# A change to a kernel

A Trainium2 kernel in raw Bass. Each change is traced through the code before it is run; then its result is given, and at the end why.

## The inputs

From the reference program:

~~~python
kernel_name = 'mk_gnn_resnorm_d2_gnn_r8_30dd6c'
~~~

The reference program's inputs, by name, type and shape:

~~~text
x: float32 [6250, 128]
src: int32 [106250]
dst: int32 [106250]
edge_attr_3: float32 [106250, 3]
edge_type_4: int32 [106250]
edge_weight: float32 [106250]
L0_gnn_W_up0: float32 [32, 32]
L0_gnn_W_up1: float32 [32, 32]
L0_gnn_mlp_w0: float32 [8, 64]
L0_gnn_mlp_b0: float32 [64]
L0_gnn_mlp_w1: float32 [64, 64]
L0_gnn_mlp_b1: float32 [64]
L0_gnn_mlp_w2: float32 [64, 128]
L0_gnn_mlp_b2: float32 [128]
L0_gnn_W_out0: float32 [64, 32]
L0_gnn_W_out1: float32 [64, 32]
L1_gnn_W1: float32 [4, 256, 128]
L1_gnn_b1: float32 [4, 128]
L1_gnn_W2: float32 [4, 128, 128]
L1_gnn_b2: float32 [4, 128]
L1_gnn_attn_w: float32 [4, 256]
L1_gnn_attn_b: float32 [4]
L1_gnn_w_ih: float32 [384, 128]
L1_gnn_w_hh: float32 [384, 128]
L1_gnn_b_ih: float32 [384]
L1_gnn_b_hh: float32 [384]
L1_gnn_ln_gamma: float32 [128]
L1_gnn_ln_beta: float32 [128]
~~~

## The kernel

This version passes the check below. Parts that the changes do not touch are left out, as marked.

~~~python
import concourse.bass as bass
from concourse import mybir
from concourse.alu_op_type import AluOpType as ALU
from contextlib import ExitStack
P = 128
N = 6250
E = 106250
H = 128
MUL = 32
NB = 8
T = 4
WIN = 32
TPS = 8
PPS = TPS // 2
STEPS = -(-E // (P * TPS))
TILES = STEPS * TPS
LTILES = TILES + 2 * TPS
NT = -(-N // P)
NP = NT * P
NACC = NP + 16
GRP = 7
NG = NT // GRP
PW = H + 1
HID = 64
ECH = 16
SPC = STEPS // (ECH // 2)
HALF = P * TPS // 2
# ... lines 28 to 33 left out
def spread(ap, at, n):
    ap = ap.unsqueeze(at)
    shape = list(ap.shape)
    shape[at] = n
    return ap.to_broadcast(shape)
class Own:
    def __init__(self, eng, sem):
        self.eng, self.sem, self.n = eng, sem, 0
    def did(self, ins):
        self.n += 1
        ins.then_inc(self.sem, 1)
        return self.n
    def then(self, ins):
        self.eng.wait_ge(self.sem, self.did(ins))
class Mem:
    def __init__(self, nc, ctx):
        self.nc, self.ctx = nc, ctx
    def sb(self, name, shape, dt=f32):
        return self.ctx.enter_context(self.nc.sbuf_tensor(name, shape, dt))
    def ps(self, name, shape, dt=f32):
        return self.ctx.enter_context(self.nc.psum_tensor(name, shape, dt))
    def sem(self, name):
        return self.ctx.enter_context(self.nc.semaphore(name))
    def sems(self, name, n):
        return [self.sem(f"{name}{k}") for k in range(n)]
def build(nc, a, out):
    top = ExitStack()
    with top:
# ... lines 62 to 68 stand in the diff
            dloc=m.sb("dloc", [P, LTILES]),
            typef=m.sb("typef", [P, LTILES]),
            left=m.sb("left", [P, LTILES]),
            start=m.sb("start", [1, LTILES // 2], i32),
            n_left=m.sb("n_left", [1, 1], i32),
# ... lines 74 to 80 stand in the diff
            x1=nc.dram_tensor("x1_d", [NP, H], f32).ap(),
            p_tab=nc.dram_tensor("p_tab_d", [NP * T, PW], f32).ap(),
            q_tab=nc.dram_tensor("q_tab_d", [NACC * T, PW], f32).ap(),
        )
        with ExitStack() as layer0:
            w = layer0_weights(nc, Mem(nc, layer0))
# ... lines 87 to 92 stand in the diff
        leftover1(nc, k, dram)
        update(nc, a, k, dram, out)
def layer0_weights(nc, m):
# ... lines 96 to 103 stand in the diff
    own.then(e.tensor_copy(hi, src))
    own.then(e.tensor_tensor(rest, src, hi, ALU.subtract))
    own.then(e.tensor_copy(mid, rest))
    own.then(e.tensor_tensor(rest, rest, mid, ALU.subtract))
    own.then(e.tensor_copy(lo, rest))
def prepare(nc, a, k, dram, w):
    with ExitStack() as ctx:
        m = Mem(nc, ctx)
        acc = k["acc"]
        cols = SPC * HALF
        emb, mask = acc[:, 0:cols], acc[:, cols:2 * cols]
        vec = acc[:, 2 * cols:2 * cols + 3 * TILES].rearrange("p (t c) -> p t c", c=3)
# ... lines 116 to 133 left out
        ld_edge, ld_len, ld_vec, ld_w, ld_up, ld_x, ld_b2 = (m.sem(n) for n in (
            "ld_edge", "ld_len", "ld_vec", "ld_w", "ld_up", "ld_x", "ld_b2"))
        clear_ok, up_clear, w_clear, tab_free, gate = (m.sem(n) for n in (
            "clear_ok", "up_clear", "w_clear", "tab_free", "gate"))
        v_own, s_own, g_own = (m.sem(n) for n in ("v_own", "s_own", "g_own"))
        clip_ok, exp_ok, emb_ok, norm_ok, root_ok, hits_ok, count_ok, idx_ok, split_ok = (m.sem(n) for n in (
            "clip_ok", "exp_ok", "emb_ok", "norm_ok", "root_ok", "hits_ok", "count_ok", "idx_ok", "split_ok"))
        emb_st, stored, tr_ok, xt_ok, mm_ok, tab_ok, tab_st = (m.sem(n) for n in (
            "emb_st", "stored", "tr_ok", "xt_ok", "mm_ok", "tab_ok", "tab_st"))
        with nc.Block() as block:
            @block.sync
            def _(e):
                for q in range(ECH):
                    e.dma_start(emb[NB * q:NB * q + NB, :],
                                a["length"][q:q + 1, :].to_broadcast([NB, cols])).then_inc(ld_len, 16)
# ... lines 149 to 153 left out
                e.dma_start(vec, a["vec"]).then_inc(ld_vec, 16)
                e.wait_ge(emb_ok, 1)
                for g in range(ECH // 2):
                    e.dma_start(dram["emb"][SPC * g:SPC * g + SPC].rearrange("s r n -> r s n"),
# ... lines 158 to 172 stand in the diff
                e.wait_ge(up_clear, 1)
                e.dma_start(w_up[0:MUL, 0:MUL], a["W_up0"]).then_inc(ld_up, 16)
# ... lines 175 to 186 stand in the diff
                e.wait_ge(clip_ok, 1)
                e.activation(emb, emb, ACT.Square, bias=centre[:], scale=float(NB - 1)).then_inc(s_own, 1)
                e.wait_ge(s_own, 1)
                e.activation(emb, emb, ACT.Exp, scale=-0.5).then_inc(exp_ok, 1)
                e.wait_ge(norm_ok, 1)
                e.activation(norm2[:], norm2[:], ACT.Sqrt).then_inc(root_ok, 1)
                with e.Fori(0, NG) as g:
# ... lines 194 to 197 left out
                e.wait_ge(ld_w, 16 * 10)
            @block.gpsimd
            def _(e):
# ... lines 201 to 204 left out
                                         fill=1.0, base=0, pattern=[[-1, P]], channel_multiplier=1))
                own.then(e.iota(centre_i[:], pattern=[[0, 1]], base=0, channel_multiplier=1))
                e.iota(k["iota"][:], pattern=[[1, T * P]], base=0, channel_multiplier=0,
# ... lines 208 to 213 stand in the diff
                e.sem_inc(tab_free, 1)
                with e.Fori(0, NG) as g:
                    e.wait_ge(tr_ok, g + 1)
                    e.sem_inc(gate, 1)
                    e.dma_start(x_in[:], x_g[:, bass.ds(g * GRP, GRP), :]).then_inc(ld_x, 16)
                    e.wait_ge(tab_ok, g + 1)
                    e.sem_inc(gate, 1)
                    e.dma_start(node0_g[:, bass.ds(g * GRP, GRP), :], tab[:]).then_inc(tab_st, 16)
                    e.wait_ge(tab_st, g * 16 + 16)
                    e.sem_inc(tab_free, 1)
            @block.vector
            def _(e):
# ... lines 226 to 229 left out
                e.wait_ge(ld_len, 16 * ECH)
                own.did(e.tensor_scalar(mask, emb, 1.0, float(NB) ** 0.5, ALU.is_le, ALU.mult))
                e.wait_ge(v_own, own.n)
                e.tensor_scalar(emb, emb, 0.0, 1.0, ALU.max, ALU.min).then_inc(clip_ok, 1)
# ... lines 234 to 244 left out
                own.then(e.tensor_tensor(k["dloc"][:].rearrange(pairs, t=2), dstf[:].rearrange(pairs, t=2),
                                         spread(startf[:], 2, 2), ALU.subtract))
# ... lines 247 to 249 left out
                own.then(e.tensor_scalar(hit[:], k["dloc"][:], 0.0, None, ALU.is_ge))
                own.then(e.scalar_tensor_tensor(hit[:], k["dloc"][:], float(WIN), hit[:], ALU.is_lt, ALU.mult))
# ... lines 252 to 293 left out
def run_starts(e, k, j, regs):
    e.load(regs, k["start"][0:1, bass.ds(j * PPS, PPS)])
    return [e.snap(r, min_val=0, max_val=N) for r in regs]
def gather_loop(e, idx, idx_in, table, buf, landed, used, gate):
    with e.Fori(0, STEPS // 2) as i:
        for h in range(2):
            e.wait_ge(idx_in[h], i * 16 + 16)
            e.sem_inc(gate, 1)
            e.wait_ge(used, i * 2 + (h + 1))
            e.sem_inc(gate, 1)
            for t in range(TPS):
                e.indirect_dma_start(
# ... lines 306 to 330 stand in the diff
        idx = m.sb("idx0", [P, 2, TPS], u32)
# ... lines 332 to 345 stand in the diff
            def _(e):
                for h in range(2):
                    e.dma_start(idx[:, h, :], src_v[:, h * TPS:(h + 1) * TPS]).then_inc(idx_in[h], 16)
                    e.dma_start(emb[:, h, :], dram["emb"][h]).then_inc(emb_in[h], 16)
                with e.Fori(0, STEPS // 2) as i:
                    for h in range(2):
                        e.wait_ge(h1_mm, i * 2 + (h + 1))
                        e.dma_start(emb[:, h, :], dram["emb"][bass.ds(i * 2 + (h + 2), 1)]
                                    .rearrange("s r n -> (s r) n")).then_inc(emb_in[h], 16)
# ... lines 355 to 362 stand in the diff
                gather_loop(e, idx, idx_in, dram["node0"], gx, landed, used, gate)
            @block.scalar
            def _(e):
# ... lines 366 to 426 stand in the diff
    def length(self, plan):
        return sum(x[0] * self.length(x[1]) if isinstance(x[0], int) else 1 for x in plan)
    def emit(self, e, name, plan, done=0, index=()):
        for x in plan:
            if isinstance(x[0], int):
                count, body = x
                size = self.length(body)
                with e.Fori(0, count) as r:
                    self.emit(e, name, body, r * size + done, (*index, r))
                done = done + count * size
            else:
                who, work = x
                if who == name:
                    e.wait_ge(self.turn, done + 1)
                    e.sem_inc(self.gate, 1)
                    work(e, index).then_inc(self.turn, 1)
                done = done + 1
def run_if_left(nc, k, m, layer, plan):
    turns = Turns(m.sem("turn"), m.sem("turn_gate"))
    with nc.Block() as block:
        def part(name):
            def run(e):
                flag = e.alloc_register(f"left{layer}_{name}")
                e.load([flag], k["n_left"][0:1, 0:1])
                with e.If_ne(flag, 0):
                    if name == "sync":
                        e.sem_inc(turns.turn, 1)
# ... lines 454 to 458 left out
def arrived(e, sem, value, turn_nop):
    e.wait_ge(sem, value)
    e.sem_inc(turn_nop, 1)
    return e.nop()
def gather_all(e, idx, table, buf, sem):
    for t in range(TPS):
        e.indirect_dma_start(out=buf[:, t, :], out_offset=None, in_=table,
                             in_offset=bass.IndirectOffsetOnAxis(ap=idx[:, t:t + 1], axis=0)).then_inc(sem, 16)
def leftover0(nc, a, k, dram, w):
# ... lines 468 to 480 stand in the diff
            e.dma_start(idx[:], src_v[:, bass.ds(j * TPS, TPS)]).then_inc(in_l, 16)
            return arrived(e, in_l, j * 32 + 32, nop)
        def gather(e, index):
            gather_all(e, idx, dram["node0"], gx, gather_l)
# ... lines 485 to 504 stand in the diff
            e.tensor_scalar(at_node[:], at_node[:], float(P), None, ALU.subtract)
            return e.tensor_tensor(at, at, ps_a[:], ALU.add)
        run_if_left(nc, k, m, 0, [(STEPS, [
            ("sync", load), ("gpsimd", gather),
            ("tensor", lambda e, _: layer0_mlp1(e, w, emb[:], ps_h)),
            ("scalar", lambda e, _: e.activation(h1[:], ps_h[:], ACT.Silu, bias=w["b0"][:])),
# ... lines 511 to 518 stand in the diff
        m = Mem(nc, ctx)
        idx, idx_q = m.sb("idx_r", [P, TPS], u32), m.sb("idx_rq", [P, TPS], u32)
        gp, gq = m.sb("gp_r", [P, TPS, PW]), m.sb("gq_r", [P, TPS, PW])
        hid, score = m.sb("hid_r", [P, TPS, H]), m.sb("score_r", [P, TPS])
        sc_t = m.sb("sc_tr", [P, TPS, T])
        hot, hot_n = m.sb("hot_r", [P, TPS, T * P]), m.sb("hot_nr", [P, TPS, P])
        at_key, at_node = m.sb("at_key", [P, TPS]), m.sb("at_node_r", [P, TPS])
        ps_g, ps_s = m.ps("ps_gr", [P, T * P]), m.ps("ps_sr", [T, P])
        in_r, gather_r, nop = m.sem("in_r"), m.sem("gather_r"), m.sem("nop_r")
        def load(e, index):
            j, = index
            cols = bass.ds(j * TPS, TPS)
            e.dma_start(idx[:], dram["p_idx"][:, cols]).then_inc(in_r, 16)
            e.dma_start(idx_q[:], dram["q_idx"][:, cols]).then_inc(in_r, 16)
# ... lines 533 to 537 left out
        def add_rows(e, index):
            cols = bass.ds(index[0] * TPS, TPS)
            e.tensor_copy(at_node[:], k["left"][:, cols])
            e.scalar_tensor_tensor(at_key[:], k["left"][:, cols], float(T), k["typef"][:, cols], ALU.mult, ALU.add)
            e.tensor_tensor(sc_t[:], spread(k["iota"][:, 0:T], 1, TPS), spread(k["typef"][:, cols], 2, T),
                            ALU.is_equal)
# ... lines 544 to 548 left out
        def match(e, index):
            e.tensor_tensor(hot_n[:], spread(k["iota"][:, 0:P], 1, TPS), spread(at_node[:], 2, P), ALU.is_equal)
            return e.tensor_tensor(hot[:], spread(k["iota"][:], 1, TPS), spread(at_key[:], 2, T * P), ALU.is_equal)
        def sums(e, index):
# ... lines 553 to 557 left out
        def add(e, index):
            at = k["acc"][:, bass.ds(index[1] * (T * P), T * P)]
# ... lines 560 to 564 left out
        run_if_left(nc, k, m, 1, [(STEPS, [
            ("sync", load), ("gpsimd", gather), ("vector", add_rows),
            ("scalar", lambda e, _: e.activation(score[:], gp[:, :, H], ACT.Sigmoid)),
            ("vector", lambda e, _: e.tensor_tensor(sc_t[:], sc_t[:], spread(score[:], 2, T), ALU.mult)),
            ("scalar", hidden),
            (NT, [("vector", match), ("tensor", sums), ("vector", add)]),
        ])])
def between(nc, a, k, dram):
    with ExitStack() as ctx:
# ... lines 574 to 580 stand in the diff
        o_t, x1_t = m.sb("o_t", [P, GRP * P]), m.sb("x1_t", [P, GRP * P])
        p_buf, q_buf = m.sb("p_buf", [P, GRP, T * PW]), m.sb("q_buf", [P, GRP, T * PW])
        stats, mv, rstd = m.sb("stats", [P, GRP, 6]), m.sb("mv", [P, GRP, 2]), m.sb("rstd", [P, GRP])
        ps_o, ps_t = m.ps("ps_o", [P, 2, 512]), m.ps("ps_t1", [P, 8, P])
        ps_p, ps_q = m.ps("ps_p", [P, 2, 512]), m.ps("ps_q", [P, 2, 512])
        ld_w, w_clear, w_ok, own_s, x_ld, x_used, o_mm, o_ok, t_mm, sum_ok, var_ok, root_ok, x1_ok = (
            m.sem(n + "_b") for n in ("ld_w", "w_clear", "w_ok", "own", "x_ld", "x_used", "o_mm", "o_ok", "t_mm",
                                      "sum_ok", "var_ok", "root_ok", "x1_ok"))
        gate = m.sem("gate_b")
        t1_mm, t1_ok, p_mm, q_mm, p_ok, q_ok, x1_st, p_st, q_st, z_st = (
            m.sem(n + "_b") for n in ("t1_mm", "t1_ok", "p_mm", "q_mm", "p_ok", "q_ok", "x1_st", "p_st", "q_st", "z_st"))
        x_g = a["x"].rearrange("(t p) f -> p t f", p=P)
        x1_g = dram["x1"].rearrange("(t p) f -> p t f", p=P)
        p_g = dram["p_tab"].rearrange("(t p y) f -> p t (y f)", p=P, y=T)
        q_g = dram["q_tab"][0:NP * T, :].rearrange("(t p y) f -> p t (y f)", p=P, y=T)
        with nc.Block() as block:
            @block.sync
# ... lines 598 to 606 stand in the diff
                                .rearrange("t i o -> i t o")).then_inc(ld_w, 16)
                e.dma_start(bias_q[:, :, 0:H], spread(a["b1"], 0, P)).then_inc(ld_w, 16)
                e.dma_start(att_b[:], a["attn_b"].to_broadcast([P, T])).then_inc(ld_w, 16)
                pad = (NACC - NP) * T
                e.dma_start(dram["q_tab"][NP * T:NACC * T, :], k["zero"][0:pad, 0:PW]).then_inc(z_st, 16)
                for s in (p_st, q_st):
                    e.sem_inc(s, 16)
                with e.Fori(0, NG) as g:
                    rows = bass.ds(g * GRP, GRP)
                    e.wait_ge(x_used, g + 1)
                    e.dma_start(x_in[:], x_g[:, rows, :]).then_inc(x_ld, 16)
                    e.wait_ge(x1_ok, g + 1)
                    e.dma_start(x1_g[:, rows, :], x1[:]).then_inc(x1_st, 16)
                    e.wait_ge(p_ok, g * GRP + GRP)
                    e.dma_start(p_g[:, rows, :], p_buf[:]).then_inc(p_st, 16)
                    e.wait_ge(q_ok, g * GRP + GRP)
                    e.dma_start(q_g[:, rows, :], q_buf[:]).then_inc(q_st, 16)
# ... lines 624 to 626 left out
            def _(e):
                e.memset(w_out[:], 0.0).then_inc(w_clear, 1)
            @block.scalar
            def _(e):
                with e.Fori(0, NG) as g:
# ... lines 632 to 637 left out
                    e.activation(x1_t[:].rearrange("p (t n) -> p t n", t=GRP), ps_t[:, 0:GRP, :], ACT.Copy)\
                        .then_inc(t1_ok, 1)
                    for t in range(GRP):
                        e.wait_ge(p_mm, g * GRP + (t + 1))
                        if t == 0:
                            e.wait_ge(p_st, g * 16 + 16)
                        e.activation(p_buf[:, t, :].rearrange("p (b n) -> p b n", b=2), ps_p[:, :, 0:2 * PW],
# ... lines 645 to 659 stand in the diff
                        last = e.transpose(ps_t[:, t, :], o_t[:, t * P:(t + 1) * P], k["ident"][:])
                    last.then_inc(t_mm, 1)
# ... lines 662 to 666 left out
                    for t in range(GRP):
                        lhs = x1_t[:, t * P:(t + 1) * P]
                        for wt, ps, mm, ok in ((wp, ps_p, p_mm, p_ok), (wq, ps_q, q_mm, q_ok)):
                            if t:
                                e.wait_ge(ok, g * GRP + t)
                            for b in range(2):
                                last = e.matmul(ps[:, b, 0:2 * PW], lhs, wt[:, 2 * PW * b:2 * PW * (b + 1)],
# ... lines 674 to 676 left out
            def _(e):
                own = Own(e, own_s)
                e.wait_ge(ld_w, 16 * 14)
                e.wait_ge(w_clear, 1)
# ... lines 681 to 689 stand in the diff
                e.sem_inc(x_used, 1)
                bias = bias_q[:].rearrange("p t n -> p (t n)")
                with e.Fori(0, NG) as g:
                    e.wait_ge(t_mm, g + 1)
                    e.wait_ge(x_ld, g * 16 + 16)
                    e.scalar_tensor_tensor(x1[:], ps_t[:, 0:GRP, :], 1.0 / ((2 * MUL) ** 0.5 * 16.0), x_in[:],
                                           ALU.mult, ALU.add).then_inc(sum_ok, 1)
                    e.wait_ge(sum_ok, g * 4 + 1)
                    e.sem_inc(x_used, 1)
# ... lines 699 to 701 left out
                    for t in range(GRP):
# ... lines 703 to 705 left out
                        e.tensor_tensor(q_buf[:, t, :].rearrange("p (b n) -> p b n", b=2), ps_q[:, :, 0:2 * PW],
                                        bias.rearrange("p (b n) -> p b n", b=2), ALU.add).then_inc(q_ok, 1)
def norm_stats(e, x, stats, mv, rstd, own, at, var_ok, gate):
    for t in range(GRP):
        last = e.bn_stats(stats[:, t, :], x[:, t, :])
# ... lines 711 to 714 left out
        last = e.bn_aggr(mv[:, t, :], stats[:, t, :])
# ... lines 716 to 722 left out
        last = e.tensor_scalar(out[:, t, :], x[:, t, :], mv[:, t, 0:1], rstd[:, t:t + 1],
                               ALU.subtract, ALU.mult)
    return last
def clear_sums(nc, k):
    with ExitStack() as ctx:
        with nc.Block() as block:
            half = T * NACC // 2
# ... lines 730 to 736 left out
def edges1(nc, k, dram):
    with ExitStack() as ctx:
        m = Mem(nc, ctx)
        QT = TPS // 2
# ... lines 741 to 743 left out
        hot = m.sb("hot1", [P, 2, TPS, P])
# ... lines 745 to 755 left out
        idx_in, win_in, landed = m.sems("idx_in1", 2), m.sems("win_in", 2), m.sems("landed1", 2)
        used, gate, hot_ok, x_mm, x_ok, e_mm, pre_ok, score_ok, hid_ok, sc_ok, sum_mm, acc_own, acc_own2 = (
            m.sem(n + "_1") for n in ("used", "gate", "hot_ok", "x_mm", "x_ok", "e_mm", "pre_ok", "score_ok",
                                      "hid_ok", "sc_ok", "sum_mm", "acc_own", "acc_own2"))
        with nc.Block() as block:
            @block.sync
            def _(e):
                regs = start_registers(e, "window")
# ... lines 764 to 783 left out
            def _(e):
                with e.Fori(0, STEPS) as j:
# ... lines 786 to 788 left out
                    for q in range(2):
# ... lines 790 to 792 left out
                        for t in range(QT):
                            last = e.activation(hid[:, q, t, :], pre[:, q, t, 0:H], ACT.Relu,
                                                scale=score[:, q, t:t + 1])
# ... lines 796 to 828 left out
            def _(e):
                def one_hot(j, h):
                    tiles = bass.ds(j * TPS, TPS) if not isinstance(j, int) else slice(j * TPS, (j + 1) * TPS)
                    e.tensor_tensor(hot_n[:, h], spread(k["iota"][:, 0:WIN], 1, TPS),
                                    spread(k["dloc"][:, tiles], 2, WIN), ALU.is_equal)
                    e.tensor_tensor(hot_t[:, h], spread(k["iota"][:, 0:T], 1, TPS),
                                    spread(k["typef"][:, tiles], 2, T), ALU.is_equal)
                    e.tensor_tensor(hot[:, h], spread(k["iota"][:, 0:P], 1, TPS),
                                    spread(k["key"][:, tiles], 2, P), ALU.is_equal).then_inc(hot_ok, 1)
                regs = start_registers(e, "sum1")
# ... lines 839 to 870 left out
def update(nc, a, k, dram, out):
    with ExitStack() as ctx:
        m = Mem(nc, ctx)
        half_n = GRP * P // 2
        w2, b2 = m.sb("w2_1", [P, T, H]), m.sb("b2_1", [T, H])
# ... lines 876 to 878 left out
        bias, ones = m.sb("bias_g", [6, 4 * H], bf16), m.sb("ones_g", [6, P], bf16)
# ... lines 880 to 884 left out
        ps_t, ps_a = m.ps("ps_tu", [P, 8, P]), m.ps("ps_au", [P, 2, 512])
        ps_u = m.ps("ps_u", [P, 4, 512])
        ld_w, clear_b, own_s, split_ok, b_mv, x_ld, x_used, t_mm, t_ok, a_mm, a_ok, u_mm = (
            m.sem(n + "_u") for n in ("ld_w", "clear_b", "own", "split_ok", "b_mv", "x_ld", "x_used", "t_mm",
                                      "t_ok", "a_mm", "a_ok", "u_mm"))
        gate = m.sem("gate_u")
# ... lines 891 to 895 left out
        with nc.Block() as block:
            @block.sync
            def _(e):
# ... lines 899 to 913 left out
                with e.Fori(0, NG) as g:
                    rows = bass.ds(g * GRP, GRP)
# ... lines 916 to 938 left out
            def _(e):
                acc = k["acc"][:].rearrange("p (n t) -> p t n", t=T)
                e.wait_ge(ld_w, 16 * 9)
                e.wait_ge(b_mv, 16 * 6)
                with e.Fori(0, NG) as g:
# ... lines 944 to 955 left out
                    for t in range(GRP):
                        ps, at = ps_u[:, t % 4, :], slice(t * P, (t + 1) * P)
# ... lines 958 to 1019 left out
def lay_out(np, inputs):
    def flat(v, fill, n):
        v = np.asarray(v)
        pad = np.full((n - v.shape[0],) + v.shape[1:], fill, v.dtype)
        return np.concatenate([v, pad])
    def by_partition(v, tiles):
# ... lines 1026 to 1032 stand in the diff
        "src": by_partition(flat(inputs["src"], 0, LTILES * P), LTILES),
        "dst": by_partition(dst, LTILES),
# ... lines 1035 to 1041 stand in the diff
        "attn_wT": inputs[L1 + "attn_w"].T,
        "attn_b": inputs[L1 + "attn_b"].reshape(1, T),
        "w_ihT": inputs[L1 + "w_ih"].T,
        "w_hhT": inputs[L1 + "w_hh"].T,
        "b_ih": inputs[L1 + "b_ih"].reshape(1, 3 * H),
        "b_hh": inputs[L1 + "b_hh"].reshape(1, 3 * H),
        "gamma": inputs[L1 + "ln_gamma"].reshape(1, H),
# ... lines 1049 to 1055 left out
~~~

## The check

Each version is built for the chip and then run in the instruction-level simulator with its race detector on. The run must end, and the outputs must be finite and agree with the reference within bounds. A version can fail by a data race, a semaphore race, a deadlock, NaN or inf, wrong values, a read of memory that it has not written, or a refusal by the build. The simulator fills memory that was never written with NaN and refuses most reads of bytes that still belong to an earlier tile. The race detector takes semaphore waits and drains, with what follows from them, as order. Queue order serves between TensorE's matmuls and transposes, except in the row-tile case below; on another engine it does not order a compute instruction's write after an earlier compute instruction's read, whatever the distance. It also counts as data races, when nothing orders them, two engines on one PSUM bank and 32-partition quadrant, reads included; two matmuls from different row tiles of one tiling mode into one bank and quadrant; and two Pool instructions in which different Q7 cores both read or both write the same 16 partitions, the cores being counted from each operand's start partition. A wait on an engine's compute instruction covers its earlier compute instructions. Most reads of SBUF or PSUM bytes last written under another tensor's name are refused, padding included.

## Change 1, to the kernel above

~~~diff
--- before.py
+++ after.py
@@ -62,7 +62,6 @@
         m = Mem(nc, top)
         k = dict(
             acc=m.sb("acc", [P, T * NACC]),
-            acc_s=m.sb("acc_s", [P, NACC]),
             ident=m.sb("ident", [P, P]),
             iota=m.sb("iota", [P, T * P]),
             key=m.sb("key", [P, LTILES]),
@@ -74,7 +73,7 @@
             zero=m.sb("zero", [P, 512]),
         )
         dram = dict(
-            emb=nc.dram_tensor("emb_d", [STEPS + 2, 2 * NB, HALF], f32).ap(),
+            emb=nc.dram_tensor("emb_d", [STEPS + 3, 2 * NB, HALF], f32).ap(),
             node0=nc.dram_tensor("node0_d", [NP, H], f32).ap(),
             p_idx=nc.dram_tensor("p_idx_d", [P, LTILES], u32).ap(),
             q_idx=nc.dram_tensor("q_idx_d", [P, LTILES], u32).ap(),
@@ -87,6 +86,7 @@
             prepare(nc, a, k, dram, w)
             edges0(nc, a, k, dram, w)
             leftover0(nc, a, k, dram, w)
+        k["acc_s"] = m.sb("acc_s", [P, NACC])
         between(nc, a, k, dram)
         clear_sums(nc, k)
         edges1(nc, k, dram)
@@ -96,8 +96,8 @@
     return dict(
         w0=m.sb("w0", [2 * NB, P]), b0=m.sb("b0", [P, 1]),
         w1=m.sb("w1", [P, P]), b1=m.sb("b1", [P, 1]),
-        w2=m.sb("w2", [P, P]),
-        b2=m.sb("b2", [3, P], bf16), ones=m.sb("ones", [3, P], bf16),
+        w2=m.sb("w2", [P, 2 * P]),
+        b2=m.sb("b2", [3, 2 * P], bf16), ones=m.sb("ones", [3, P], bf16),
         y=m.sb("y", [P, TILES, 3]),
     )
 def split3(e, own, src, hi, mid, lo, rest):
@@ -158,15 +158,17 @@
                                 emb[2 * NB * g:2 * NB * (g + 1), :].rearrange("r (s n) -> r s n", s=SPC))\
                         .then_inc(emb_st, 16)
                 e.wait_ge(clear_ok, 1)
-                for s in range(2):
+                for s in range(3):
                     e.dma_start(dram["emb"][STEPS + s], k["zero"][0:2 * NB, :]).then_inc(stored, 16)
                 e.wait_ge(idx_ok, 2)
                 e.dma_start(dram["p_idx"], p_idx[:]).then_inc(stored, 16)
                 e.dma_start(dram["q_idx"], q_idx[:]).then_inc(stored, 16)
                 e.wait_ge(split_ok, 1)
                 for r, part in enumerate((b2_hi, b2_mid, b2_lo)):
-                    e.dma_start(w["b2"][r:r + 1, :], part[r:r + 1, :]).then_inc(stored, 16)
-                e.wait_ge(stored, 16 * (2 + 2 + 3))
+                    for half in range(2):
+                        e.dma_start(w["b2"][r:r + 1, P * half:P * (half + 1)], part[r:r + 1, :])\
+                            .then_inc(stored, 16)
+                e.wait_ge(stored, 16 * (3 + 2 + 6))
                 e.wait_ge(emb_st, 16 * (ECH // 2))
             @block.scalar
             def _(e):
@@ -175,12 +177,12 @@
                 for c in range(3):
                     e.dma_start(w_up[MUL + c:MUL + c + 3 * (MUL - 1) + 1:3, MUL * (c + 1):MUL * (c + 2)],
                                 a["W_up1"]).then_inc(ld_up, 16)
-                e.wait_ge(w_clear, 2)
+                e.wait_ge(w_clear, 3)
                 for half in range(2):
                     lo, hi = HID * half, HID * (half + 1)
                     e.dma_start(w["w0"][NB * half:NB * (half + 1), lo:hi], a["mlp_w0"]).then_inc(ld_w, 16)
                     e.dma_start(w["w1"][lo:hi, lo:hi], a["mlp_w1"]).then_inc(ld_w, 16)
-                    e.dma_start(w["w2"][lo:hi, :], a["mlp_w2"]).then_inc(ld_w, 16)
+                    e.dma_start(w["w2"][lo:hi, P * half:P * (half + 1)], a["mlp_w2"]).then_inc(ld_w, 16)
                     e.dma_start(w["b0"][lo:hi, :], a["mlp_b0"]).then_inc(ld_w, 16)
                     e.dma_start(w["b1"][lo:hi, :], a["mlp_b1"]).then_inc(ld_w, 16)
                 e.dma_start(b2f[:], a["mlp_b2"].to_broadcast([3, P])).then_inc(ld_b2, 16)
@@ -208,6 +210,7 @@
                        allow_small_or_imprecise_dtypes=True)
                 e.memset(w["w0"][:], 0.0).then_inc(w_clear, 1)
                 e.memset(w["w1"][:], 0.0).then_inc(w_clear, 1)
+                e.memset(w["w2"][:], 0.0).then_inc(w_clear, 1)
                 e.memset(k["zero"][:], 0.0).then_inc(clear_ok, 1)
                 x_g = a["x"].rearrange("(t p) f -> p t f", p=P)
                 node0_g = dram["node0"].rearrange("(t p) f -> p t f", p=P)
@@ -306,25 +309,50 @@
                     out=buf[:, h, t, :], out_offset=None, in_=table,
                     in_offset=bass.IndirectOffsetOnAxis(ap=idx[:, h, t:t + 1], axis=0),
                 ).then_inc(landed[h], 16)
-def layer0_messages(e, w, ps_w, gx, msg):
-    out = msg[:].rearrange("p t (b c m) -> p t b c m", b=2, c=4)
-    wt = ps_w[:].rearrange("p t (i m) -> p t i m", i=4)
-    e.tensor_tensor(out[:, :, :, 3, :], wt[:, :, 0:2, :], spread(gx[:, :, 0:MUL], 2, 2), ALU.mult)
-    for b in range(2):
-        last = e.tensor_tensor(out[:, :, b, 0:3, :], spread(wt[:, :, 2 + b, :], 2, 3),
-                               gx[:, :, MUL:H].rearrange("p t (c m) -> p t c m", c=3), ALU.mult)
-    return last
+def tiles_of(x):
+    return x.rearrange("p t (i m) -> p t i m", m=MUL)
+def upper(x):
+    return x.bitcast(bf16).rearrange("p (n two) -> p n two", two=2)[:, :, 1]
 def layer0_mlp1(e, w, emb, ps_h):
     return e.matmul(ps_h[:], w["w0"][:], emb, start=True, stop=True)
 def layer0_mlp3(e, w, h2, ps_w):
-    for half in range(2):
-        lo = HID * half
-        for t in range(T):
-            ps = ps_w[:, T * half + t, :]
-            e.matmul(ps, w["ones"][:], w["b2"][:], start=True, stop=False)
-            last = e.matmul(ps, h2[lo:lo + HID, t * P:(t + 1) * P], w["w2"][lo:lo + HID, :],
-                            start=False, stop=True)
+    for t in range(PPS):
+        ps = ps_w[:, 2 * t:2 * t + 2, :]
+        e.matmul(ps, w["ones"][:], w["b2"][:], start=True, stop=False)
+        last = e.matmul(ps, h2[:, t * P:(t + 1) * P], w["w2"][:], start=False, stop=True)
     return last
+class Messages:
+    def __init__(self, m, tag=""):
+        self.msg = m.sb("msg" + tag, [P, 2, TPS * H])
+        self.rest = m.sb("rest" + tag, [P, 2, TPS * H])
+        self.low = m.sb("low" + tag, [P, 2, TPS * H], bf16)
+        self.ws = m.sb("ws" + tag, [P, TPS, MUL])
+        self.vy = m.sb("vy" + tag, [P, TPS, 3, MUL])
+        self.cols = [self.msg[:, b, :].rearrange("p (t i m) -> p t i m", t=TPS, m=MUL) for b in range(2)]
+    def scale_s(self, e, wt, s):
+        return e.tensor_tensor(self.ws[:], wt[:, :, 1, :], s, ALU.mult)
+    def plain(self, e, wt, s, v, y):
+        e.tensor_tensor(self.vy[:], v, spread(y, 3, MUL), ALU.mult)
+        e.tensor_tensor(self.cols[0][:, :, 3, :], wt[:, :, 0, :], s, ALU.mult)
+        return e.tensor_tensor(self.cols[0][:, :, 0:3, :], spread(wt[:, :, 2, :], 2, 3), v, ALU.mult)
+    def by_component(self, e, tile, y):
+        for c in range(3):
+            last = e.activation(self.cols[1][:, tile, c, :], self.ws[:, tile, :], ACT.Copy, scale=y[:, c:c + 1])
+        return last
+    def dot(self, e, wt, own, at):
+        first = self.vy[:, :, 0, :]
+        e.tensor_tensor(first, first, self.vy[:, :, 1, :], ALU.add).then_inc(own, 1)
+        e.wait_ge(own, at + 1)
+        e.tensor_tensor(first, first, self.vy[:, :, 2, :], ALU.add).then_inc(own, 1)
+        e.wait_ge(own, at + 2)
+        return e.tensor_tensor(self.cols[1][:, :, 3, :], wt[:, :, 3, :], first, ALU.mult)
+    def split_rest(self, e, b):
+        return e.tensor_tensor(self.rest[:, b, :], self.msg[:, b, :], upper(self.msg[:, b, :]), ALU.subtract)
+    def split_low(self, e, b):
+        return e.tensor_tensor(self.low[:, b, :], self.rest[:, b, :], upper(self.rest[:, b, :]), ALU.subtract)
+    def parts(self, tile, b):
+        at = slice(tile * H, (tile + 1) * H)
+        return [upper(self.msg[:, b, at]), upper(self.rest[:, b, at]), self.low[:, b, at]]
 def edges0(nc, a, k, dram, w):
     with ExitStack() as ctx:
         m = Mem(nc, ctx)
@@ -332,14 +360,15 @@
         emb = m.sb("emb0", [2 * NB, 2, HALF])
         gx = m.sb("gx0", [P, 2, TPS, H])
         h1, h2 = m.sb("h1", [P, HALF]), m.sb("h2", [P, HALF])
-        msg = m.sb("msg", [P, TPS, 2 * H])
-        hot = m.sb("hot0", [P, TPS, 4, WIN])
+        msgs = [Messages(m, str(h)) for h in range(2)]
+        hot = m.sb("hot0", [P, 2, TPS, WIN], bf16)
         ps_h1, ps_h2 = m.ps("ps_h1", [P, HALF]), m.ps("ps_h2", [P, HALF])
-        ps_w = m.ps("ps_w", [P, TPS, H])
-        ps_a = m.ps("ps_a", [P, PPS, 4, WIN])
+        ps_w = m.ps("ps_w", [P, 2, TPS, H])
+        ps_a = m.ps("ps_a", [P, 2, 2 * PPS, 2, WIN])
         idx_in, emb_in, landed = m.sems("idx_in", 2), m.sems("emb_in", 2), m.sems("landed", 2)
-        used, gate, h1_mm, h1_ok, h2_mm, h2_ok, w_mm, hot_own, msg_ok, sum_mm, acc_own = (m.sem(n) for n in (
-            "used", "gate0", "h1_mm", "h1_ok", "h2_mm", "h2_ok", "w_mm", "hot_own", "msg_ok", "sum_mm", "acc_own"))
+        used, gate, h1_mm, h1_ok, h2_mm, h2_ok, w_mm, plain_ok, ws_ok, y_ok, own, msg_ok, sum_mm, acc_own = (
+            m.sem(n) for n in ("used", "gate0", "h1_mm", "h1_ok", "h2_mm", "h2_ok", "w_mm", "plain_ok", "ws_ok",
+                               "y_ok", "own0", "msg_ok", "sum_mm", "acc_own"))
         src_v = a["src"].bitcast(u32)
         with nc.Block() as block:
             @block.sync
@@ -355,8 +384,10 @@
                         e.wait_ge(landed[h], i * (16 * TPS) + 16 * TPS)
                         e.dma_start(idx[:, h, :], src_v[:, bass.ds(i * (2 * TPS) + (h + 2) * TPS, TPS)])\
                             .then_inc(idx_in[h], 16)
+                e.wait_ge(h1_mm, STEPS + 1)
+                e.dma_start(emb[:, 0, :], dram["emb"][STEPS + 2]).then_inc(emb_in[0], 16)
                 for h in range(2):
-                    e.wait_ge(emb_in[h], 16 * (STEPS // 2 + 1))
+                    e.wait_ge(emb_in[h], 16 * (STEPS // 2 + 2 - h))
                     e.wait_ge(idx_in[h], 16 * (STEPS // 2 + 1))
             @block.gpsimd
             def _(e):
@@ -366,61 +397,99 @@
                 def silu(out, ps, bias, mm, ok, value):
                     e.wait_ge(mm, value)
                     e.activation(out[:], ps[:], ACT.Silu, bias=bias[:]).then_inc(ok, 1)
-                silu(h1, ps_h1, w["b0"], h1_mm, h1_ok, 1)
-                silu(h2, ps_h2, w["b1"], h2_mm, h2_ok, 1)
-                with e.Fori(0, STEPS) as j:
-                    silu(h1, ps_h1, w["b0"], h1_mm, h1_ok, j + 2)
-                    silu(h2, ps_h2, w["b1"], h2_mm, h2_ok, j + 2)
+                e.preload_act_table(ACT.Silu)
+                for n in range(2):
+                    silu(h1, ps_h1, w["b0"], h1_mm, h1_ok, n + 1)
+                    silu(h2, ps_h2, w["b1"], h2_mm, h2_ok, n + 1)
+                silu(h1, ps_h1, w["b0"], h1_mm, h1_ok, 3)
+                with e.Fori(0, STEPS // 2) as i:
+                    for h in range(2):
+                        e.wait_ge(ws_ok, i * 2 + (h + 1))
+                        for t in range(TPS):
+                            last = msgs[h].by_component(e, t, w["y"][:, bass.ds(i * (2 * TPS) + (h * TPS + t), 1), :]
+                                                        .rearrange("p t c -> p (t c)"))
+                        last.then_inc(y_ok, 1)
+                        silu(h2, ps_h2, w["b1"], h2_mm, h2_ok, i * 2 + (h + 3))
+                        silu(h1, ps_h1, w["b0"], h1_mm, h1_ok, i * 2 + (h + 4))
             @block.tensor
             def _(e):
-                def first(h, emb_value, value):
+                def first(h, emb_value):
                     e.wait_ge(emb_in[h], emb_value)
                     layer0_mlp1(e, w, emb[:, h, :], ps_h1).then_inc(h1_mm, 1)
                 def second(value):
                     e.wait_ge(h1_ok, value)
                     e.matmul(ps_h2[:], w["w1"][:], h1[:], start=True, stop=True).then_inc(h2_mm, 1)
-                first(0, 16, 1)
+                def third(h, value):
+                    e.wait_ge(h2_ok, value)
+                    layer0_mlp3(e, w, h2, ps_w[:, h]).then_inc(w_mm, 1)
+                first(0, 16)
                 second(1)
+                first(1, 16)
+                third(0, 1)
+                second(2)
+                first(0, 32)
+                e.sem_inc(plain_ok, 1)
                 with e.Fori(0, STEPS // 2) as i:
                     for h in range(2):
-                        first(1 - h, i * 16 + 16 * (1 + h), i * 2 + (h + 2))
-                        e.wait_ge(h2_ok, i * 2 + (h + 1))
-                        layer0_mlp3(e, w, h2, ps_w).then_inc(w_mm, 1)
-                        second(i * 2 + (h + 2))
+                        e.wait_ge(plain_ok, i * 2 + (h + 1))
+                        third(1 - h, i * 2 + (h + 2))
+                        second(i * 2 + (h + 3))
+                        first(1 - h, i * 16 + (32 + 16 * h))
                         e.wait_ge(msg_ok, i * 2 + (h + 1))
                         for p in range(PPS):
-                            for lhs, rhs in ((slice(0, H), slice(0, 1)), (slice(H, 2 * H), slice(1, 4))):
+                            for b in range(2):
                                 for t in range(2):
-                                    last = e.matmul(ps_a[:, p, rhs, :], msg[:, 2 * p + t, lhs],
-                                                    hot[:, 2 * p + t, rhs, :], start=t == 0, stop=t == 1)
+                                    for n, part in enumerate(msgs[h].parts(2 * p + t, b)):
+                                        last = e.matmul(ps_a[:, h, p, b, :], part, hot[:, h, 2 * p + t, :],
+                                                        start=t + n == 0, stop=t + n == 3)
                         last.then_inc(sum_mm, 1)
             @block.vector
             def _(e):
-                acc = k["acc"][:].rearrange("p (v n) -> p v n", v=4)
+                acc = k["acc"][:, 0:2 * NACC].rearrange("p (b n) -> p b n", b=2)
                 regs = start_registers(e, "sum0")
+                def messages(i, h):
+                    j = i * 2 + h
+                    tiles = bass.ds(j * TPS, TPS)
+                    wt, x, mine = tiles_of(ps_w[:, h]), tiles_of(gx[:, h]), msgs[h]
+                    s, v, y = x[:, :, 0, :], x[:, :, 1:4, :], w["y"][:, tiles, :]
+                    e.tensor_tensor(hot[:, h], spread(k["iota"][:, 0:WIN], 1, TPS),
+                                    spread(k["dloc"][:, tiles], 2, WIN), ALU.is_equal)
+                    e.wait_ge(w_mm, j + 1)
+                    e.wait_ge(landed[h], i * (16 * TPS) + 16 * TPS)
+                    mine.scale_s(e, wt, s).then_inc(ws_ok, 1)
+                    mine.plain(e, wt, s, v, y).then_inc(own, 1)
+                    e.wait_ge(own, j * OWN + 1)
+                    e.sem_inc(used, 1)
+                    mine.dot(e, wt, own, j * OWN + 1).then_inc(plain_ok, 1)
+                    mine.split_rest(e, 0).then_inc(own, 1)
+                    e.wait_ge(own, j * OWN + 4)
+                    mine.split_low(e, 0)
+                    e.wait_ge(y_ok, j + 1)
+                    e.wait_ge(plain_ok, j + 2)
+                    mine.split_rest(e, 1).then_inc(own, 1)
+                    e.wait_ge(own, j * OWN + 5)
+                    mine.split_low(e, 1).then_inc(msg_ok, 1)
+                def add_windows(i, h):
+                    j = i * 2 + h
+                    starts = run_starts(e, k, j, regs)
+                    e.wait_ge(sum_mm, j + 1)
+                    for p in range(PPS):
+                        at = acc[:, :, bass.ds(starts[p], WIN)]
+                        e.wait_ge(acc_own, j * PPS + (p + 1))
+                        e.tensor_tensor(at, at, ps_a[:, h, p], ALU.add).then_inc(acc_own, 1)
+                OWN = 5
                 e.sem_inc(used, 2)
-                with e.Fori(0, STEPS // 2) as i:
-                    for h in range(2):
-                        j = i * 2 + h
-                        tiles = bass.ds(j * TPS, TPS)
-                        e.tensor_tensor(hot[:, :, 0, :], spread(k["iota"][:, 0:WIN], 1, TPS),
-                                        spread(k["dloc"][:, tiles], 2, WIN), ALU.is_equal).then_inc(hot_own, 1)
-                        e.wait_ge(hot_own, j + 1)
-                        e.tensor_tensor(hot[:, :, 1:4, :], spread(hot[:, :, 0, :], 2, 3),
-                                        spread(w["y"][:, tiles, :], 3, WIN), ALU.mult)
-                        e.wait_ge(w_mm, j + 1)
-                        e.wait_ge(landed[h], i * (16 * TPS) + 16 * TPS)
-                        layer0_messages(e, w, ps_w, gx[:, h], msg).then_inc(msg_ok, 1)
-                        e.wait_ge(msg_ok, j + 1)
-                        e.sem_inc(used, 1)
-                        starts = run_starts(e, k, j, regs)
-                        e.wait_ge(sum_mm, j + 1)
-                        for p in range(PPS):
-                            at = acc[:, :, bass.ds(starts[p], WIN)]
-                            if p:
-                                e.wait_ge(acc_own, j * PPS + p)
-                            e.tensor_tensor(at, at, ps_a[:, p], ALU.add).then_inc(acc_own, 1)
-                        e.wait_ge(acc_own, j * PPS + PPS)
+                e.sem_inc(acc_own, 1)
+                messages(0, 0)
+                with e.Fori(0, STEPS // 2 - 1) as i:
+                    messages(i, 1)
+                    add_windows(i, 0)
+                    messages(i + 1, 0)
+                    add_windows(i, 1)
+                messages(STEPS // 2 - 1, 1)
+                for h in range(2):
+                    add_windows(STEPS // 2 - 1, h)
+                e.wait_ge(acc_own, STEPS * PPS + 1)
 class Turns:
     def __init__(self, turn, gate):
         self.turn, self.gate = turn, gate
@@ -468,13 +537,14 @@
     with ExitStack() as ctx:
         m = Mem(nc, ctx)
         idx, emb = m.sb("idx_l", [P, TPS], u32), m.sb("emb_l", [2 * NB, HALF])
-        gx, msg = m.sb("gx_l", [P, TPS, H]), m.sb("msg_l", [P, TPS, 2 * H])
+        gx, msgs = m.sb("gx_l", [P, TPS, H]), Messages(m, "_l")
         h1, h2 = m.sb("h1_l", [P, HALF]), m.sb("h2_l", [P, HALF])
-        hot, at_node = m.sb("hot_l", [P, TPS, 4, P]), m.sb("at_node", [P, TPS])
-        ps_h, ps_w, ps_a = m.ps("ps_hl", [P, HALF]), m.ps("ps_wl", [P, TPS, H]), m.ps("ps_al", [P, 4, P])
-        in_l, gather_l, nop = m.sem("in_l"), m.sem("gather_l"), m.sem("nop_l")
+        hot, at_node = m.sb("hot_l", [P, TPS, P], bf16), m.sb("at_node", [P, TPS])
+        ps_h, ps_w, ps_a = m.ps("ps_hl", [P, HALF]), m.ps("ps_wl", [P, TPS, H]), m.ps("ps_al", [P, 2, P])
+        in_l, gather_l, nop, dot_own = m.sem("in_l"), m.sem("gather_l"), m.sem("nop_l"), m.sem("dot_own")
         src_v = a["src"].bitcast(u32)
-        acc = k["acc"][:].rearrange("p (v n) -> p v n", v=4)
+        acc = k["acc"][:, 0:2 * NACC].rearrange("p (b n) -> p b n", b=2)
+        wt, x = tiles_of(ps_w[:]), tiles_of(gx[:])
         def load(e, index):
             j, = index
             e.dma_start(emb[:], dram["emb"][bass.ds(j, 1)].rearrange("s r n -> (s r) n")).then_inc(in_l, 16)
@@ -485,20 +555,27 @@
             return arrived(e, gather_l, index[0] * (16 * TPS) + 16 * TPS, nop)
         def messages(e, index):
             e.tensor_copy(at_node[:], k["left"][:, bass.ds(index[0] * TPS, TPS)])
-            return layer0_messages(e, w, ps_w, gx, msg)
+            msgs.scale_s(e, wt, x[:, :, 0, :])
+            return msgs.plain(e, wt, x[:, :, 0, :], x[:, :, 1:4, :], w["y"][:, bass.ds(index[0] * TPS, TPS), :])
+        def by_component(e, index):
+            for t in range(TPS):
+                last = msgs.by_component(e, t, w["y"][:, bass.ds(index[0] * TPS + t, 1), :]
+                                         .rearrange("p t c -> p (t c)"))
+            return last
+        def both(split):
+            def work(e, index):
+                split(e, 0)
+                return split(e, 1)
+            return work
         def match(e, index):
-            return e.tensor_tensor(hot[:, :, 0, :], spread(k["iota"][:, 0:P], 1, TPS),
-                                   spread(at_node[:], 2, P), ALU.is_equal)
-        def scale(e, index):
-            for c in range(3):
-                last = e.tensor_tensor(hot[:, :, 1 + c, :], hot[:, :, 0, :],
-                                       spread(w["y"][:, bass.ds(index[0] * TPS, TPS), c], 2, P), ALU.mult)
-            return last
+            return e.tensor_tensor(hot[:], spread(k["iota"][:, 0:P], 1, TPS), spread(at_node[:], 2, P),
+                                   ALU.is_equal)
         def sums(e, index):
-            for cols, kinds in ((slice(0, H), slice(0, 1)), (slice(H, 2 * H), slice(1, 4))):
+            for b in range(2):
                 for t in range(TPS):
-                    last = e.matmul(ps_a[:, kinds, :], msg[:, t, cols], hot[:, t, kinds, :],
-                                    start=t == 0, stop=t == TPS - 1)
+                    for n, part in enumerate(msgs.parts(t, b)):
+                        last = e.matmul(ps_a[:, b, :], part, hot[:, t, :], start=t + n == 0,
+                                        stop=t + n == TPS + 1)
             return last
         def add(e, index):
             at = acc[:, :, bass.ds(index[1] * P, P)]
@@ -511,8 +588,10 @@
             ("tensor", lambda e, _: e.matmul(ps_h[:], w["w1"][:], h1[:], start=True, stop=True)),
             ("scalar", lambda e, _: e.activation(h2[:], ps_h[:], ACT.Silu, bias=w["b1"][:])),
             ("tensor", lambda e, _: layer0_mlp3(e, w, h2, ps_w)),
-            ("vector", messages),
-            (NT, [("vector", match), ("vector", scale), ("tensor", sums), ("vector", add)]),
+            ("vector", messages), ("scalar", by_component),
+            ("vector", lambda e, index: msgs.dot(e, wt, dot_own, index[0] * 2)),
+            ("vector", both(msgs.split_rest)), ("vector", both(msgs.split_low)),
+            (NT, [("vector", match), ("tensor", sums), ("vector", add)]),
         ])])
 def leftover1(nc, k, dram):
     with ExitStack() as ctx:
@@ -574,7 +653,7 @@
         m = Mem(nc, ctx)
         half_n = GRP * P // 2
         out_a, out_b = m.sb("out_a", [P, MUL]), m.sb("out_b", [P, MUL])
-        w_out = m.sb("w_out", [P, 4, H])
+        w_out = m.sb("w_out", [P, 2, H])
         w_p, w_q, bias_q = m.sb("w_p", [P, T, PW]), m.sb("w_q", [P, T, PW]), m.sb("bias_q", [P, T, PW])
         att, att_b = m.sb("att", [P, 2, T]), m.sb("att_b", [P, T])
         x_in, x1 = m.sb("x_in1", [P, GRP, H]), m.sb("x1", [P, GRP, H])
@@ -598,9 +677,9 @@
             def _(e):
                 for c in range(3):
                     e.dma_start(out_a[MUL * c:MUL * (c + 1), :], a["W_out1"][MUL:2 * MUL, :]).then_inc(ld_w, 16)
-                    e.dma_start(out_b[MUL * c:MUL * (c + 1), :], a["W_out0"][MUL:2 * MUL, :]).then_inc(ld_w, 16)
+                    e.dma_start(out_b[MUL * c:MUL * (c + 1), :], a["W_out1"][0:MUL, :]).then_inc(ld_w, 16)
                 e.dma_start(out_a[3 * MUL:P, :], a["W_out0"][0:MUL, :]).then_inc(ld_w, 16)
-                e.dma_start(out_b[3 * MUL:P, :], a["W_out1"][0:MUL, :]).then_inc(ld_w, 16)
+                e.dma_start(out_b[3 * MUL:P, :], a["W_out0"][MUL:2 * MUL, :]).then_inc(ld_w, 16)
                 for part, tab in enumerate((w_p, w_q)):
                     e.dma_start(att[:, part, :], a["attn_wT"][H * part:H * (part + 1), :]).then_inc(ld_w, 16)
                     e.dma_start(tab[:, :, 0:H], a["W1"][:, H * part:H * (part + 1), :]
@@ -645,15 +724,15 @@
                                      ACT.Copy).then_inc(p_ok, 1)
             @block.tensor
             def _(e):
-                acc = k["acc"][:].rearrange("p (v n) -> p v n", v=4)
+                acc = k["acc"][:, 0:2 * NACC].rearrange("p (b n) -> p b n", b=2)
                 wp, wq = (x[:].rearrange("p t n -> p (t n)") for x in (w_p, w_q))
                 e.wait_ge(w_ok, 1)
                 with e.Fori(0, NG) as g:
                     for b in range(2):
-                        for v in range(4):
+                        for v in range(2):
                             last = e.matmul(ps_o[:, b, 0:half_n], w_out[:, v, :],
                                             acc[:, v, bass.ds(g * (GRP * P) + b * half_n, half_n)],
-                                            start=v == 0, stop=v == 3)
+                                            start=v == 0, stop=v == 1)
                     last.then_inc(o_mm, 1)
                     e.wait_ge(o_ok, g + 1)
                     for t in range(GRP):
@@ -681,9 +760,9 @@
                 for c in range(3):
                     rows, vec = slice(MUL * c, MUL * (c + 1)), slice(MUL + c, MUL + c + 3 * (MUL - 1) + 1, 3)
                     e.tensor_copy(w_out[rows, 0, vec], out_a[rows, :])
-                    e.tensor_scalar(w_out[rows, 1 + c, 0:MUL], out_b[rows, :], 3.0 ** -0.5, None, ALU.mult)
-                    e.tensor_copy(w_out[3 * MUL:P, 1 + c, vec], out_b[3 * MUL:P, :])
+                    e.tensor_copy(w_out[rows, 1, vec], out_b[rows, :])
                 e.tensor_copy(w_out[3 * MUL:P, 0, 0:MUL], out_a[3 * MUL:P, :])
+                e.tensor_scalar(w_out[3 * MUL:P, 1, 0:MUL], out_b[3 * MUL:P, :], 3.0 ** -0.5, None, ALU.mult)
                 e.tensor_copy(bias_q[:, :, H], att_b[:])
                 e.tensor_copy(w_p[:, :, H], att[:, 0, :])
                 e.tensor_copy(w_q[:, :, H], att[:, 1, :]).then_inc(w_ok, 1)
@@ -1026,7 +1105,7 @@
         v = v.reshape(tiles, P, *v.shape[1:]).swapaxes(0, 1)
         return np.ascontiguousarray(v)
     dst = flat(inputs["dst"], N, LTILES * P)
-    length = flat(inputs["edge_weight"], 0.0, TILES * P).reshape(ECH // 2, SPC, 2, HALF)
+    length = flat(inputs["edge_weight"], 0.0, TILES * P).reshape(ECH // 2, SPC, PPS, 2, P)
     L0, L1 = "L0_gnn_", "L1_gnn_"
     arrays = {
         "x": flat(inputs["x"], 0.0, NP),
@@ -1035,7 +1114,7 @@
         "type": by_partition(flat(inputs["edge_type_4"], 0, LTILES * P), LTILES),
         "start": dst[::2 * P].reshape(1, LTILES // 2),
         "vec": by_partition(flat(inputs["edge_attr_3"], 0.0, TILES * P), TILES),
-        "length": length.transpose(0, 2, 1, 3).reshape(ECH, SPC * HALF),
+        "length": length.transpose(0, 3, 1, 2, 4).reshape(ECH, SPC * HALF),
         "mlp_b0": inputs[L0 + "mlp_b0"].reshape(HID, 1),
         "mlp_b1": inputs[L0 + "mlp_b1"].reshape(HID, 1),
         "mlp_b2": inputs[L0 + "mlp_b2"].reshape(1, P),
~~~

### Trace

1. Hunks, in order.
 - `acc_s` moves from `k` to after layer 0.
 - `emb_d` grows to STEPS+3 = 107 rows.
 - `w2` becomes [128,256] and `b2` [3,256].
 - `prepare`: 3 zero rows, 6 `b2` DMAs, `stored` total 11, `w_clear` 3, a `w2` memset.
 - `layer0_mlp3` is rewritten and `Messages` is new.
 - `edges0`: two message sets, bf16 `hot`, `ps_w` and `ps_a` doubled, semaphores `plain_ok, ws_ok, y_ok, own0`, loops skewed.
 - `leftover0` uses the same pieces.
 - `between`: `w_out` has 2 blocks.
 - `lay_out`: `length` is permuted.

2. Space. STEPS=104, TILES=832, LTILES=848, NACC=6288. `k` without `acc_s` is about 120512 bytes per partition, and `w` about 12864. In `edges0`: idx 64, emb 4096, gx 8192, h1/h2 4096, two Messages of 24576 each, hot 1024, giving 66624. The total is about 200000 against about 212992 usable, a margin of about 13 KB. PSUM: ps_h1 1 bank, ps_h2 1, ps_w 8192 bytes = 4, ps_a 4096 bytes = 2. That is exactly 8, with each `h` on its own banks.

3. Does anything read `acc_s` unwritten? It is created before `between`. `clear_sums` runs before `edges1`, but its body is left out, so the writing line is not shown.

4. `prepare` counts. `stored`: 3 rows + 2 indices + 6 = 11, matching `16 * (3 + 2 + 6)`. Three memsets increment `w_clear`, and scalar waits for 3 before the `w2` DMAs. `ld_w` stays 2×5 = 10. The six pieces cover all of `b2`.

5. MLP layout. `length` becomes (8,13,4,2,128) transposed to (8,2,13,4,128), so row half = tile parity and column = pair*128+p. `h2[:, t*P:(t+1)*P]` against block-diagonal `w2` gives tile 2t in columns 0–127 and 2t+1 in 128–255, which is `ps_w[:, 2*t:2*t+2, :]`: 1024 bytes inside one bank. Each group closes before the next `start`, so the bank-wide bit clearing in the Trainium skill's PSUM page harms no open group. The output AP is [128,2,128] and the moving one [3,256]: equal counts; no printed line shows a shape check.

6. Arithmetic. Old blocks: v=0 held wt2·v_c and wt0·s; v=1..3 held y_c times wt3·v and wt1·s. New block 0 holds wt2·v_c, wt0·s; block 1 holds wt1·s·y_c and wt3·(v·y). `w_out[rows, 1, vec]` takes `W_out1[0:MUL]`, and rows 96–127 take `W_out0[MUL:2*MUL]` times 3^-0.5. Both match the swapped `out_b` loads.

7. Is the three-part split exact? `upper` truncates to 8 significant bits; the rest has at most 16, its upper 8, the low at most 8, which bf16 holds. `start=t + n == 0` is true only at (0,0); `stop=t + n == 3` only at (1,2). In the leftover, 9 is reached only at (7,2). Values agree.

8. `emb` stream. `first` runs 3 + 104 = 107 times. Slot 0 receives 16 + 52·16 + 16 = 864, and the last need at i=51, h=1 is 816+48 = 864. Slot 1 receives 848 and the need is 816+32 = 848. The extra load waits for `h1_mm` 105, the last reader of step 104 in slot 0. Row 106 exists and is zeroed.

9. PE and ACT order. At step j, PE does third(j+2), second(j+3), first(j+4); ACT does h2(j+3), h1(j+4). `third` waits `h2_ok` j+2, freeing ps_h2 for `second`; `second` waits `h1_ok` j+3, freeing ps_h1 for `first`. ACT overwrites h2 after `h2_mm` j+3, which covers the earlier `third`. Likewise h1.

10. Does it stall? j=0: w_mm 1 comes from the prologue; ACT's prologue gives h1_ok 3 and h2_ok 2; PE runs third, second(3), first #4 before waiting `msg_ok` 1. Vector step 0 needs y_ok 1, available from `ws_ok` 1. Step 1 needs y_ok 2, after ACT's h2(3) and h1(4), already fed. A middle step repeats this. At j=103 vector is outside the loop, and ACT and PE finish with values 106, 107 and w_mm 105. No cycle.

11. Reuse across steps. `hot`, `msg`, `rest`, `low` of slot h are rewritten in messages(j), which follows add_windows(j-2) and its `sum_mm` wait. ACT's write into `cols[1]` waits `ws_ok`, after that same point. `ws` is rewritten after `y_ok` j-1. `vy` is rewritten after dot(j-2), closed by `e.wait_ge(plain_ok, j + 2)` in that earlier call. `ps_a[:, h]` is rewritten after `msg_ok` j+1, which covers the adds of j-2. Banks of the two `h` differ, so reads and matmuls never share one.

12. `own` per step: plain 1, dot 2 and 3, rest0 4, rest1 5; waits j*5+1, +2, +3, +4, +5. Each in-place or chained vector read has its wait, as the DRAIN warning in the Trainium skill's VectorE page requires. `acc_own` starts at 1 and ends at 417.

13. dot(0) needs only w_mm 1 from tensor, so it may land before tensor's own increment. Can a wait be met by the wrong one? Tensor's wait for j+1 follows its own increment in program order, so it still needs j dots, exactly those freeing `ps_w[1-h]`. Vector's wait for 2 at j=0 needs both, since dot(1) is issued after it. Every wait therefore means one fixed set. The two first increments are unordered, which a strict detector might dislike; this remains the main doubt.

14. ACT `Copy` with `scale=y[:, c:c + 1]` at a register offset: the Trainium skill's ScalarE page allows per-partition scale pointers and lists copy as filler in every table set. How the builder takes a register offset there is not shown. Each VectorE op has at most one PSUM input.

15. `leftover0`: turns serialise all work. `dot_own` takes 2 per j and waits 2j+1, 2j+2. ws is written a turn before `by_component`; split_low follows split_rest by a turn.

16. Weighing: counts, reuse and arithmetic all close. The riskiest new access is `third` overwriting `ps_w[1-h]`, closed by `e.wait_ge(plain_ok, i * 2 + (h + 1))`. The two-engine increments of that semaphore are the only visible crack, and a semaphore race would be the likeliest failure. The forecast is a pass.

Verdict before the run: it passes the check (chance of passing: 62 in 100).

### Result

The version passed the check.

## Why change 1 passed

A near version failed with a data race:

~~~text
PsumBankConflict: PSUM bank conflict (core 0): PE WRITE(ps_a) and the earlier DVE READ(ps_a) both use PSUM bank 6, partitions 0-31, and nothing orders them: the earlier instruction is DVE instruction #64 and engine PE is only synchronized with DVE instructions through #63.
Prior Instruction I-1129 : DVE TensorTensor out=[dt.float32@acc_set:R[DVE_tmp_1132][[25152, 128], [6288, 2], [1, 32]]] in=[dt.float32@acc_set:R[DVE_tmp_1132][[25152, 128], [6288, 2], [1, 32]], dt.float32@ps_a_set:[[512, 128], [1, 64]]] op=AluOpType.add  update:S[acc_own]++1
[cut]
~~~

From that version to this one:

~~~diff
--- before.py
+++ after.py
@@ -365,5 +365,5 @@
         ps_h1, ps_h2 = m.ps("ps_h1", [P, HALF]), m.ps("ps_h2", [P, HALF])
         ps_w = m.ps("ps_w", [P, 2, TPS, H])
-        ps_a = m.ps("ps_a", [P, 2, PPS, 2, WIN])
+        ps_a = m.ps("ps_a", [P, 2, 2 * PPS, 2, WIN])
         idx_in, emb_in, landed = m.sems("idx_in", 2), m.sems("emb_in", 2), m.sems("landed", 2)
         used, gate, h1_mm, h1_ok, h2_mm, h2_ok, w_mm, plain_ok, ws_ok, y_ok, own, msg_ok, sum_mm, acc_own = (
~~~

The weakest place is the skewed vector loop. `messages(i, 1)` raises `msg_ok` before `add_windows(i, 0)` runs, so TensorE may write the sums of the next step while VectorE still reads those of this one. Nothing orders the two; only separate banks keep them apart.

`ps_a = m.ps("ps_a", [P, 2, 2 * PPS, 2, WIN])` does that. It holds 2·8·2·32 fp32, 4096 bytes per partition, so each `h` fills one 2 KiB bank although only PPS = 4 of the 8 slots are used. Reuse of the same `h` two steps later is ordered: the `msg_ok` that TensorE awaits is raised by a `messages` call placed after `add_windows` of that `h`.

The near version has `PPS` in place of `2 * PPS`: 2048 bytes, both halves in one bank. Its message shows this: the `ps_a` read has a row of 512 elements, bank 6 is shared, and PE is synchronized only through DVE #63 while the read is #64. The PE write is likely the other half's sums; the message does not name its slice.

The rule comes from the message and the Trainium skill's PSUM page: two engines on one bank and quadrant collide even at disjoint columns. Before the change one bank sufficed, because each `msg_ok` followed the previous step's adds. The near version on a chip: not run.

The trace in hindsight. Step 11 decided it: the two halves of `ps_a` have different banks, and rewriting one half waits on a `msg_ok` that covers its adds. Step 2 supplied the count, 1 + 1 + 4 + 2 = 8 banks. The recounted 200000 bytes, 107 `first` calls and final `acc_own` of 417 agree with the code.

Step 13's doubt over the two first increments of `plain_ok` is settled for the checker, as are the shape match of step 5 and the register-offset scale of step 14. Step 3 rested on the left-out body of `clear_sums`.

To carry over. When a loop is skewed so that TensorE fills one half of a double-buffered PSUM tensor while VectorE reads the other, count the bytes per half: where the halves share a partition quadrant, each needs its own 2 KiB bank, even if padding is the only way to get it.
